# A change to a kernel

A Trainium2 kernel in raw Bass. Each change is traced through the code before it is run; then its result is given, and at the end why.

## The inputs

From the reference program:

~~~python
kernel_name = 'mk_xattn_seq_d1_seqx_r8_172d52'
_drawn_inputs = setup_inputs
def setup_inputs(seed: int=0):
    np.random.seed(seed)
    _w = jnp.asarray
    def _rec_inputs():
        import jax
        import jax.numpy as jnp
        _rk = jax.random.key(seed)
        x = 7.22e-05 + 1 * jax.random.normal(jax.random.fold_in(_rk, 1), (8, 100, 128), jnp.float32)
        _lenS = 100 - jax.random.randint(jax.random.fold_in(_rk, 7), (8,), 0, max(1, 100 // 4) + 1, jnp.int32)
        _lenS2 = 1444 - jax.random.randint(jax.random.fold_in(_rk, 8), (8,), 0, max(1, 1444 // 4) + 1, jnp.int32)
        _ctx_1024P = jax.random.normal(jax.random.fold_in(_rk, 11), (8, 16, 128), jnp.float32)
        _ctx_1024c = jax.random.dirichlet(jax.random.fold_in(_rk, 511), 0.3 * jnp.ones((16,), jnp.float32), (8, 1444))
        _ctx_1024t = jnp.einsum('bsk,bkd->bsd', _ctx_1024c, _ctx_1024P)
        _ctx_1024t = _ctx_1024t * jax.lax.rsqrt(jnp.mean(jnp.square(_ctx_1024t)) + 1e-12) * 0.953939
        ctx_1024 = 4.13588e-05 + 0.999923 * (_ctx_1024t + 0.3 * jax.random.normal(jax.random.fold_in(_rk, 611), (8, 1444, 128), jnp.float32))
        return (x, ctx_1024)
    x, ctx_1024 = _rec_inputs()
    def _L0_xattn_setup():
        import jax, jax.numpy as jnp
        import numpy as np
        N_HEAD, M_DIM, K_DIM, V_DIM = (16, 128, 64, 64)
        LN_EPS = 1e-05
        key = jax.random.key(seed)
        ks = jax.random.split(key, 10)
        B, L = (4, 256)
        q = jax.random.normal(ks[0], (B, L, M_DIM), dtype=jnp.float32)
        k = jax.random.normal(ks[1], (B, L, M_DIM), dtype=jnp.float32)
        v = jax.random.normal(ks[2], (B, L, M_DIM), dtype=jnp.float32)
        s = 1.0 / np.sqrt(M_DIM)
        W_qs = jax.random.normal(ks[3], (M_DIM, N_HEAD * K_DIM), dtype=jnp.float32) * s
        W_ks = jax.random.normal(ks[4], (M_DIM, N_HEAD * K_DIM), dtype=jnp.float32) * s
        W_vs = jax.random.normal(ks[5], (M_DIM, N_HEAD * V_DIM), dtype=jnp.float32) * s
        fc_w = jax.random.normal(ks[6], (N_HEAD * V_DIM, M_DIM), dtype=jnp.float32) * (1.0 / np.sqrt(N_HEAD * V_DIM))
        fc_b = jnp.zeros((M_DIM,), dtype=jnp.float32)
        ln_g = jnp.ones((M_DIM,), dtype=jnp.float32)
        ln_b = jnp.zeros((M_DIM,), dtype=jnp.float32)
        return {'q': q, 'k': k, 'v': v, 'W_qs': W_qs, 'W_ks': W_ks, 'W_vs': W_vs, 'fc_w': fc_w, 'fc_b': fc_b, 'ln_g': ln_g, 'ln_b': ln_b}
    _L0_xattn_all = _L0_xattn_setup()
    _L0_xattn_in = {k: v for k, v in _L0_xattn_all.items() if k in ('W_qs', 'W_ks', 'W_vs', 'fc_w', 'fc_b', 'ln_g', 'ln_b')}
    del _L0_xattn_all
    return {'x': x, 'ctx_1024': ctx_1024, 'L0_xattn_W_qs': _L0_xattn_in['W_qs'], 'L0_xattn_W_ks': _L0_xattn_in['W_ks'], 'L0_xattn_W_vs': _L0_xattn_in['W_vs'], 'L0_xattn_fc_w': _L0_xattn_in['fc_w'], 'L0_xattn_fc_b': _L0_xattn_in['fc_b'], 'L0_xattn_ln_g': _L0_xattn_in['ln_g'], 'L0_xattn_ln_b': _L0_xattn_in['ln_b']}
def setup_inputs(seed=0):
    import zlib
    import numpy as np
    out = dict(_drawn_inputs(seed))
    spreads = {'L0_xattn_fc_b': (0.0, 0.1), 'L0_xattn_ln_g': (1.0, 0.2), 'L0_xattn_ln_b': (0.0, 0.1)}
    factors = {}
    for name, (base, spread) in spreads.items():
        noise = np.random.default_rng([zlib.crc32(name.encode()), seed]).standard_normal(out[name].shape)
        drawn = base * np.exp(spread * noise) if base else spread * noise
        out[name] = jnp.asarray(drawn.astype(out[name].dtype))
    for name, factor in factors.items():
        out[name] = (out[name] * factor).astype(out[name].dtype)
    return out
~~~

## The kernel

This version passes the check below. Parts that the changes do not touch are left out, as marked.

~~~python
from contextlib import ExitStack
import concourse.bass as bass
from concourse import mybir
F32 = mybir.dt.float32
F32R = mybir.dt.float32r
ALU = mybir.AluOpType
ACT = mybir.ActivationFunctionType
AX = mybir.AxisListType
P = 128
HEADS = 16
WARM_UP = 8
KD = 64
TEMPERATURE = float(KD) ** 0.5
LN_EPS = 1e-5
SLOTS = 12
CHUNKS = 3
CS = SLOTS // CHUNKS
QG = 4
RING = 5
TBANKS = 2
GROUPS = [range(0, 3), range(3, 6), range(6, 9), range(9, 13)]
NG = len(GROUPS)
SIDE = {2: [("q", 0)], 4: [("proj", 0)], 5: [("ctxT", 0)], 6: [("q", 1)], 7: [("ctxT", 1)], 8: [("q", 2)],
        9: [("ctxT", 2)], 11: [("q", 3)]}
NEXT = ("q", "ctxT")
PREV = ("proj",)
def cross_attention(nc, x, ctx, w_q, w_k, w_v, fc_w, fc_b, ln_g, ln_b, out):
    B, Q, D = x.shape
    K = ctx.shape[1]
    V = fc_w.shape[1]
    ROWS = HEADS * Q
    TILES = -(-ROWS // P)
    PAIRS = HEADS * KD // P
    FULL, REST = divmod(K, SLOTS)
    assert D == P and V == P and Q <= P and REST == CS and TILES == GROUPS[-1].stop
    def keys_on(c):
        return FULL + 1 if c == 0 else FULL
    WIDTH = [CS * keys_on(c) for c in range(CHUNKS)]
    START = [sum(WIDTH[:c]) for c in range(CHUNKS)]
    assert sum(WIDTH) == K and max(WIDTH) <= 512
    def rows(t):
        return min(P, ROWS - P * t)
    def group_of(t):
        return next(g for g in range(NG) if t in GROUPS[g])
    def group_rows(g):
        return sum(rows(t) for t in GROUPS[g])
    NC = CHUNKS * TILES
    QBLOCKS = HEADS // QG
    QB = QG * Q
    def q_block_of(t):
        return (P * t + rows(t) - 1) // QB
    def step_entries(t):
        scores = [("s", t + 1, c) for c in range(CHUNKS)]
        side = [(kind, t, n) for kind, n in SIDE.get(t, [])]
        return side + scores if t == TILES - 1 else scores + side
    order = [e for t in range(TILES) for e in step_entries(t)]
    short = -len(order) % RING
    rounds = [RING - 1] * short + [RING] * ((len(order) - short * (RING - 1)) // RING)
    bank_of = dict(zip(order, [bank for r in rounds for bank in range(r)], strict=True))
    early = ([("xT", 0), ("wqT", 0), ("wkT", 0), ("A", 0), ("A", 1)] + [("ctxT", c) for c in range(CHUNKS)]
             + [("q", 0)] + [("s", 0, c) for c in range(CHUNKS)]
             + [("q", 1), ("wqT", 1), ("wkT", 1), ("A", 2), ("A", 3), ("q", 2), ("q", 3), ("xT", 1)])
    LATE = {0: [("wvT", 0), ("wvT", 1)], 1: [("M", 0), ("M", 1)], 2: [("M", 2), ("M", 3)]}
    late = [e for t in LATE for e in LATE[t]]
    PRODUCT = {}
    for g in range(NG):
        each = SLOTS // len(GROUPS[g])
        for i, t in enumerate(GROUPS[g]):
            PRODUCT[t] = range(each * i, each * i + each)
    EARLY = RING + TBANKS + 1
    early_bank = {e: n % EARLY for n, e in enumerate(early)}
    def copied(e):
        return sum(f[0] not in ("s", "q", "ctxT") for f in early[:early.index(e) + 1])
    with ExitStack() as stack:
        def sb(name, shape, dt=F32):
            return stack.enter_context(nc.sbuf_tensor(name, shape, dt))
        def sem(name):
            return stack.enter_context(nc.semaphore(name))
        ident = sb("ident", [P, P])
        recip_line = nc.dram_tensor("recip_line", [NG, 512], F32, kind="Internal").ap()
        zeros = sb("zeros", [P, P])
# ... lines 82 to 99 left out
        A = sb("A", [P, HEADS, P])
        M = sb("M", [P, HEADS, P])
        xT = sb("xT", [P, B * Q])
        x_in = sb("x_in", [Q, B, P])
        x_res = sb("x_res", [Q, B, P])
        w_in = sb("w_in", [P, HEADS * KD])
        wk_in = sb("wk_in", [P, HEADS * KD])
        wT = sb("wT", [P, PAIRS, P])
        wkT = sb("wkT", [P, PAIRS, P])
        fc_in = sb("fc_in", [P, PAIRS, P])
# ... lines 110 to 118 left out
        ring = [stack.enter_context(nc.psum_tensor(f"ring{i}", [P, 512], F32)) for i in range(RING)]
        tbank = [stack.enter_context(nc.psum_tensor(f"tbank{i}", [P, CS, P], F32)) for i in range(TBANKS)]
        pv = stack.enter_context(nc.psum_tensor("pv", [P, 512], F32))
        early_banks = ring + [bank[:, :, :].rearrange("p s r -> p (s r)") for bank in tbank] + [pv]
        ident_zeroed, ident_ready = sem("ident_zeroed"), sem("ident_ready")
        filler_set = sem("filler_set")
        x_loaded, wq_loaded, wk_loaded, wv_loaded = sem("x_loaded"), sem("wq_loaded"), sem("wk_loaded"), sem("wv_loaded")
        fc_loaded, rows_loaded, ctx_loaded = sem("fc_loaded"), sem("rows_loaded"), sem("ctx_loaded")
        zeros_set = sem("zeros_set")
        early_filled, early_copied = sem("early_filled"), sem("early_copied")
        late_filled, late_copied = sem("late_filled"), sem("late_copied")
        x_res_ready = sem("x_res_ready")
        scores_ready = sem("scores_ready")
        chunk_max = sem("chunk_max")
# ... lines 133 to 143 left out
        q_ready, q_hi_done, q_lo_done = sem("q_ready"), sem("q_hi_done"), sem("q_lo_done")
# ... lines 145 to 157 left out
        def side_work(t, first, last):
            return [(kind, n) for kind, n in SIDE.get(t, []) if in_batch(kind, first, last)]
        def there(e, first, last):
            if e[0] == "s":
                return not (last and e[1] == TILES)
            return in_batch(e[0], first, last)
        def read_out(e, b):
            kind, t, n = e
            if kind == "s":
                return exp_done, b * NC + (CHUNKS * t + n + 1)
            if kind == "q":
                return q_lo_done, b * QBLOCKS + (QBLOCKS + n + 1)
            if kind == "ctxT":
                return ctxT_lo_done, b * CHUNKS + (CHUNKS + n + 1)
            return y_ready, b
        def early_read_out(e):
            if e[0] in ("s", "q", "ctxT"):
                n = e[2] if e[0] == "s" else e[1]
                return {"s": exp_done, "q": q_lo_done, "ctxT": ctxT_lo_done}[e[0]], n + 1
            return early_copied, copied(e)
        def bank_free(e, b, first, last):
            bank = bank_of[e]
            before = [f for f in order[:order.index(e)] if bank_of[f] == bank and there(f, first, last)]
            if before:
                return read_out(before[-1], b)
            if first:
                return early_read_out([f for f in early if early_bank[f] == bank][-1])
            return read_out([f for f in order if bank_of[f] == bank][-1], b - 1)
        block = stack.enter_context(nc.Block())
        def load_ctx(sp, b):
            sp.dma_start(ctx_in[0:FULL, :, :],
                         ctx[b, 0:SLOTS * FULL, :].rearrange("(p s) d -> p s d", s=SLOTS)).then_inc(ctx_loaded, 16)
            sp.dma_start(ctx_in[FULL:FULL + 1, 0:CS, :],
                         ctx[b, SLOTS * FULL:K, :].rearrange("(p s) d -> p s d", s=CS)).then_inc(ctx_loaded, 16)
        @block.sync
        def _(sp):
            sp.dma_start(x_in[:, :, :], x.rearrange("b q d -> q b d")).then_inc(x_loaded, 16)
            sp.dma_start(w_in[:, :], w_q).then_inc(wq_loaded, 16)
            sp.dma_start(fc_in[:, :, :], fc_w.rearrange("(n p) d -> p n d", p=P)).then_inc(fc_loaded, 16)
            sp.wait_ge(early_filled, copied(("wqT", 1)))
            sp.dma_start(w_in[:, :], w_v).then_inc(wv_loaded, 16)
            def spread_reciprocals(b, g, first):
                n = len(GROUPS[g])
                sp.wait_ge(recip_ready, b * NG + g + 1)
                sp.dma_start(recip_line[g, 0:P * n].rearrange("(p t) -> p t", t=n),
                             recip[:, GROUPS[g].start:GROUPS[g].stop]).then_inc(recip_stored, 16)
                sp.wait_ge(recip_stored, b * 16 * NG + 16 * (g + 1))
                if not (first and g == 0):
                    sp.wait_ge(attended_done, b * NG + g)
# ... lines 207 to 222 left out
        def _(pool):
            pool.memset(ident[:, :], 0.0).then_inc(ident_zeroed, 1)
            pool.wait_ge(ident_zeroed, 1)
            pool.affine_select(out=ident[:, :], in_=ident[:, :], compare_op=ALU.not_equal, fill=1.0, base=0,
                               pattern=[[-1, P]], channel_multiplier=1).then_inc(ident_ready, 1)
            pool.memset(one[:, :, :], 1.0).then_inc(filler_set, 1)
            for part in (q_hi, q_lo):
                pool.memset(part[:, ROWS:TILES * P].bitcast(F32), 0.0).then_inc(filler_set, 1)
            def body(b, first, last):
                if first:
                    pool.wait_ge(filler_set, 1)
                pool.wait_ge(ctx_loaded, b * 32 + 32)
                for c in range(CHUNKS):
                    part = (slice(0, keys_on(c)), slice(CS * c, CS * c + CS))
                    if not first:
                        pool.wait_ge(pv_done, b * NG * CHUNKS + (c + 1 - CHUNKS))
                    pool.tensor_tensor(ctx_hi[part], ctx_in[part],
                                       one[0:keys_on(c), :, :].broadcast_to([keys_on(c), CS, P]), ALU.mult).then_inc(ctx_hi_done, 1)
                    pool.wait_ge(ctx_hi_done, b * CHUNKS + c + 1)
                    pool.tensor_tensor(ctx_lo[part], ctx_in[part], ctx_hi[part].bitcast(F32), ALU.subtract)\
                        .then_inc(ctx_lo_done, 1)
                if first:
                    pool.wait_ge(x_loaded, 16)
                    pool.wait_ge(rows_loaded, 48)
                    pool.tensor_tensor(x_res[:, :, :], x_in[:, :, :],
                                       rows_in[:, 0:1, :].broadcast_to([Q, B, P]), ALU.add).then_inc(x_res_ready, 1)
            batches(pool, body)
        @block.tensor
        def _(pe):
# ... lines 252 to 258 left out
            def transpose_ctx(dst, c):
                n = keys_on(c)
                for i in range(CS):
                    last = pe.transpose(dst[:, n * i:n * i + n], ctx_in[0:n, CS * c + i, :], ident[0:n, 0:n])
                last.then_inc(ctxT_ready, 1)
            def project_queries(dst, b, n):
                for i in range(QG):
                    last = pe.matmul(dst[:, Q * i:Q * i + Q], A[:, QG * n + i, :], xT[:, bass.ds(b * Q, Q)],
                                     start=True, stop=True)
                last.then_inc(q_ready, 1)
            def transpose_w(dst, source, n):
                for i in range(4):
                    pair = 4 * n + i
                    last = pe.transpose(dst[:, P * i:P * i + P], source[:, P * pair:P * pair + P], ident[:, :])
                return last
            def merge(dst, right, n):
                for i in range(4):
                    h = 8 * (n // 2) + 2 * i + n % 2
                    half = slice(KD * (h % 2), KD * (h % 2) + KD)
                    last = pe.matmul(dst[:, P * i:P * i + P], wT[half, h // 2, :], right[half, h // 2, :],
                                     start=True, stop=True)
                return last
            pe.wait_ge(zeros_set, 1)
            for _ in range(WARM_UP):
                pe.matmul(pv[:, 0:P], zeros[:, :], zeros[:, :], start=True, stop=True)
            pe.wait_ge(ident_ready, 1)
            for n, e in enumerate(early):
                dst = early_banks[early_bank[e]]
                if n >= EARLY:
                    pe.wait_ge(*early_read_out(early[n - EARLY]))
                kind = e[0]
                if kind == "xT":
                    pe.wait_ge(x_loaded, 16)
                    for i in range(B // 2):
                        last = pe.transpose(dst[:, Q * i:Q * i + Q], x_in[:, B // 2 * e[1] + i, :], ident[0:Q, 0:Q])
                    last.then_inc(early_filled, 1)
                elif kind in ("wqT", "wkT"):
                    pe.wait_ge(wq_loaded if kind == "wqT" else wk_loaded, 16)
                    transpose_w(dst, w_in if kind == "wqT" else wk_in, e[1]).then_inc(early_filled, 1)
                elif kind == "A":
                    pe.wait_ge(early_copied, copied(("wkT", e[1] // 2)))
                    merge(dst, wkT, e[1]).then_inc(early_filled, 1)
                elif kind == "ctxT":
                    pe.wait_ge(ctx_loaded, 32)
                    transpose_ctx(dst, e[1])
                elif kind == "q":
                    pe.wait_ge(early_copied, copied(("A", 2 * (e[1] // 2) + 1)))
                    project_queries(dst, 0, e[1])
                else:
                    pe.wait_ge(ctxT_lo_done, e[2] + 1)
                    pe.wait_ge(q_lo_done, 1)
                    pe.wait_ge(filler_set, 3)
                    scores(dst, 0, 0, e[2])
            def make_M(e):
                n = late.index(e)
                if n:
                    pe.wait_ge(late_copied, n)
                if e[0] == "wvT":
                    pe.wait_ge(wv_loaded, 16)
                    transpose_w(pv, w_in, e[1]).then_inc(late_filled, 1)
                else:
                    pe.wait_ge(fc_loaded, 16)
                    merge(pv, fc_in, e[1]).then_inc(late_filled, 1)
            def body(b, first, last):
                def next_scores(t, c):
                    e = ("s", t + 1, c)
                    dst = ring[bank_of[e]]
                    pe.wait_ge(*bank_free(e, b, first, last))
                    ahead = t == TILES - 1
                    tile, at = (0, b + 1) if ahead else (t + 1, b)
                    if c == 0:
                        pe.wait_ge(q_lo_done, at * 4 + q_block_of(tile) + 1)
                    if ahead:
                        pe.wait_ge(ctxT_lo_done, at * CHUNKS + c + 1)
                    scores(dst, at % 2, tile, c)
                def transpose_weights(t, c):
                    k = CHUNKS * t + c
                    n = keys_on(c)
                    dst = tbank[k % TBANKS]
                    pe.wait_ge(exp_done, b * NC + k + 1)
                    if first and k < TBANKS:
                        pe.wait_ge(early_copied, copied(early[-1]))
                        pe.wait_ge(q_lo_done, QBLOCKS)
                    else:
                        pe.wait_ge(wt_lo_done, b * NC + (k - TBANKS + 1 if k >= TBANKS else -((NC - 1 - k) % TBANKS)))
                    for i in range(CS):
                        at = START[c] + n * i
                        done = pe.transpose(dst[0:n, i, :], weights[:, t % 2, at:at + n], ident[:, :])
                    done.then_inc(wt_ready, 1)
                def side(t, kind, n):
                    dst = ring[bank_of[kind, t, n]]
                    pe.wait_ge(*bank_free((kind, t, n), b, first, last))
                    if kind == "q":
                        project_queries(dst, b + 1, n)
                    elif kind == "ctxT":
                        pe.wait_ge(ctx_loaded, b * 32 + 64)
                        transpose_ctx(dst, n)
                    else:
                        pe.wait_ge(attended_done, b * NG)
                        project_out(dst, 0, HEADS)
                def context_product(t):
# ... lines 360 to 363 left out
                    for s in slots:
                        c = s // CS
                        if s == slots.start or s % CS == 0:
                            pe.wait_ge(wt_lo_done, b * NC + CHUNKS * (GROUPS[g].start - 1) + c + 1)
                            if g == 1:
                                pe.wait_ge(ctx_lo_done, b * CHUNKS + c + 1)
                        if s == 0 and not (first and g == 1):
                            pe.wait_ge(attended_done, b * NG + g - 1)
                        product(g - 1 if g else NG - 1, s)
                for t in range(TILES):
# ... lines 374 to 377 left out
                    for c in range(CHUNKS):
                        if ahead:
                            next_scores(t, c)
                        transpose_weights(t, c)
                        if first and t in LATE and c < len(LATE[t]):
                            make_M(LATE[t][c])
                    if t < TILES - 1:
                        for kind, n in side_work(t, first, last):
                            side(t, kind, n)
# ... lines 387 to 414 left out
            project_out(ring[1], early_heads, HEADS)
        @block.scalar
        def _(act):
            act.dma_start(wk_in[:, :], w_k).then_inc(wk_loaded, 16)
            load_ctx(act, 0)
            for n, row in enumerate((fc_b, ln_g, ln_b)):
                act.dma_start(rows_in[:, n, :], row.rearrange("(a d) -> a d", a=1).broadcast_to([Q, P]))\
                  .then_inc(rows_loaded, 16)
            def exp_chunk(src, b, t, c):
                act.activation(weights[:, t % 2, START[c]:START[c] + WIDTH[c]], src[:, 0:WIDTH[c]], ACT.Exp,
                               bias=neg_max[:, t:t + 1], accum_out=row_sum[:, t, c:c + 1]).then_inc(exp_done, 1)
            def q_high(src, b, n):
                act.wait_ge(q_ready, b * 4 + n + 1)
                act.activation(q_hi[:, QB * n:QB * n + QB], src[:, 0:QB], ACT.Copy).then_inc(q_hi_done, 1)
            def ctxT_high(src, b, c):
                act.wait_ge(ctxT_ready, b * CHUNKS + c + 1)
                act.activation(ctxT_hi[:, b % 2, START[c]:START[c] + WIDTH[c]], src[:, 0:WIDTH[c]], ACT.Copy)\
                   .then_inc(ctxT_hi_done, 1)
            for n, e in enumerate(early):
                src = early_banks[early_bank[e]]
                if e[0] == "q":
                    q_high(src, 0, e[1])
                elif e[0] == "ctxT":
                    ctxT_high(src, 0, e[1])
                elif e[0] == "s":
                    if e[2] == 0:
                        act.wait_ge(max_ready, 1)
                    exp_chunk(src, 0, 0, e[2])
            def side(b, t, first, last):
                for kind, n in side_work(t, first, last):
                    src = ring[bank_of[kind, t, n]]
                    if kind == "q":
                        q_high(src, b + 1, n)
                    elif kind == "ctxT":
                        ctxT_high(src, b + 1, n)
            def body(b, first, last):
                for t in range(TILES):
# ... lines 452 to 456 left out
                    for c in range(CHUNKS):
                        k = CHUNKS * t + c
                        n = keys_on(c)
                        act.wait_ge(wt_ready, b * NC + k + 1)
                        if not (first and g < 2):
                            act.wait_ge(pv_done, (b * NG + (g - 2)) * CHUNKS + c + 1)
                        act.activation(wt_hi[g % 2][0:n, CS * c:CS * c + CS, at:at + r],
                                       tbank[k % TBANKS][0:n, :, 0:r], ACT.Copy).then_inc(wt_hi_done, 1)
                    if not (last and t == TILES - 1):
                        tile, bb = (0, b + 1) if t == TILES - 1 else (t + 1, b)
                        act.wait_ge(max_ready, bb * TILES + tile + 1)
                        for c in range(CHUNKS):
                            e = ("s", t + 1, c)
                            src = ring[bank_of[e]]
                            if tile == 0:
                                act.wait_ge(wt_ready, bb * NC + (c + 1 - CHUNKS))
                            exp_chunk(src, bb, tile, c)
                    if t < TILES - 1:
                        side(b, t, first, last)
            batches(act, body)
            act.activation(unused[:, :], one[0:Q, 0, :], ACT.Sqrt)
            act.wait_ge(var_ready, B)
            act.activation(std[:, :], var[:, :], ACT.Sqrt).then_inc(std_ready, 1)
        @block.vector
        def _(dve):
            def chunk_maximum(src, b, t, c):
                dve.wait_ge(scores_ready, b * NC + (CHUNKS * t + c + 1))
                dve.tensor_reduce(mx[:, t, c:c + 1], src[:, 0:WIDTH[c]], AX.X, ALU.max).then_inc(chunk_max, 1)
            def tile_maximum(b, t):
                dve.wait_ge(chunk_max, b * NC + CHUNKS * (t + 1))
                dve.tensor_reduce(neg_max[:, t:t + 1], mx[:, t, :], AX.X, ALU.max, negate=True)\
                   .then_inc(max_ready, 1)
            def q_low(src, b, n):
                part = slice(QB * n, QB * n + QB)
                dve.wait_ge(q_hi_done, b * 4 + n + 1)
                dve.tensor_tensor(q_lo[:, part], src[:, 0:QB], q_hi[:, part].bitcast(F32), ALU.subtract)\
                   .then_inc(q_lo_done, 1)
# ... lines 494 to 513 left out
            def normalise(src, b, count):
# ... lines 515 to 522 left out
                dve.scalar_tensor_tensor(y[:, :], centred[:, :], 1.0, centred[:, :], ALU.mult, ALU.mult,
                                         accum_out=squares[:, :]).then_inc(squares_ready, 1)
                dve.tensor_tensor(z[:, b, :], centred[:, :], rows_in[:, 1, :], ALU.mult).then_inc(z_ready, 1)
                dve.wait_ge(squares_ready, count)
                dve.tensor_scalar(var[:, bass.ds(b, 1)], squares[:, :], 1.0 / V, LN_EPS, ALU.mult, ALU.add)\
                   .then_inc(var_ready, 1)
            def copy_w(dst, src, n):
                return dve.tensor_copy(dst[:, 4 * n:4 * n + 4, :], src[:, :].rearrange("p (h d) -> p h d", h=4))
            def copy_merged(dst, src, n, scale):
                h = 8 * (n // 2) + n % 2
                return dve.tensor_scalar(dst[:, h:h + 7:2, :], src[:, :].rearrange("p (h d) -> p h d", h=4),
                                         scale, None, ALU.mult)
            def copy_late(e):
                dve.wait_ge(late_filled, late.index(e) + 1)
                copy = copy_w(wT, pv, e[1]) if e[0] == "wvT" else copy_merged(M, pv, e[1], 1.0)
                copy.then_inc(late_copied, 1)
            dve.memset(zeros[:, :], 0.0).then_inc(zeros_set, 1)
            for n, e in enumerate(early):
                src = early_banks[early_bank[e]]
                if e[0] == "q":
                    q_low(src, 0, e[1])
                elif e[0] == "ctxT":
                    ctxT_low(src, 0, e[1])
                elif e[0] == "s":
                    chunk_maximum(src, 0, 0, e[2])
                    if e[2] == CHUNKS - 1:
                        tile_maximum(0, 0)
                else:
                    dve.wait_ge(early_filled, copied(e))
                    if e[0] == "xT":
                        w = B // 2 * Q
                        copy = dve.tensor_copy(xT[:, w * e[1]:w * e[1] + w], src[:, 0:w])
                    elif e[0] == "A":
                        copy = copy_merged(A, src, e[1], 1.0 / TEMPERATURE)
                    else:
                        copy = copy_w(wT if e[0] == "wqT" else wkT, src, e[1])
                    copy.then_inc(early_copied, 1)
            def side(b, t, first, last):
                for step in [t - 1, t] if t == TILES - 1 else [t - 1] if t else []:
                    for kind, n in side_work(step, first, last):
                        src = ring[bank_of[kind, step, n]]
                        if kind == "q":
                            q_low(src, b + 1, n)
                        elif kind == "ctxT":
                            ctxT_low(src, b + 1, n)
                        else:
                            normalise(src, b - 1, b)
            def body(b, first, last):
                for t in range(TILES):
# ... lines 572 to 579 left out
                    def next_maximum(c):
                        if last and t == TILES - 1:
                            return
                        tile, bb = (0, b + 1) if t == TILES - 1 else (t + 1, b)
                        chunk_maximum(ring[bank_of["s", t + 1, c]], bb, tile, c)
                        if c == CHUNKS - 1:
                            tile_maximum(bb, tile)
                    def low_half(c):
                        k = CHUNKS * t + c
                        n = keys_on(c)
                        hi = wt_hi[g % 2][0:n, CS * c:CS * c + CS, at:at + r]
                        dve.wait_ge(wt_hi_done, b * NC + k + 1)
                        dve.tensor_tensor(wt_lo[g % 2][0:n, CS * c:CS * c + CS, at:at + r],
                                          tbank[k % TBANKS][0:n, :, 0:r], hi.bitcast(F32), ALU.subtract)\
                           .then_inc(wt_lo_done, 1)
                    next_maximum(0)
                    low_half(0)
                    next_maximum(1)
                    if first and t in LATE:
                        copy_late(LATE[t][0])
                    if t == TILES - 1:
                        side(b, t, first, last)
                    next_maximum(2)
                    low_half(1)
                    if first and t in LATE:
                        copy_late(LATE[t][1])
                    if t < TILES - 1:
                        side(b, t, first, last)
                    low_half(2)
                    if t == GROUPS[g].stop - 1:
                        tiles = slice(GROUPS[g].start, GROUPS[g].stop)
                        dve.wait_ge(exp_done, b * NC + CHUNKS * GROUPS[g].stop)
                        dve.tensor_reduce(total[:, tiles], row_sum[:, tiles, :], AX.X, ALU.add).then_inc(total_ready, 1)
                        dve.wait_ge(total_ready, b * NG + g + 1)
# ... lines 614 to 627 left out
_INS = ["x", "ctx_1024", "L0_xattn_W_qs", "L0_xattn_W_ks", "L0_xattn_W_vs", "L0_xattn_fc_w", "L0_xattn_fc_b",
        "L0_xattn_ln_g", "L0_xattn_ln_b"]
def kernel(**inputs):
# ... lines 631 to 636 left out
    for name in _INS:
        a = _np.ascontiguousarray(inputs[name])
        arrays[f"in_{name}_dram"] = a
        args.append(nc.dram_tensor(f"in_{name}_dram", a.shape, _mybir.dt.from_np(a.dtype), kind="ExternalInput").ap())
    shape = inputs["x"].shape
    args.append(nc.dram_tensor("out_0_dram", shape, _mybir.dt.float32, kind="ExternalOutput").ap())
# ... lines 643 to 646 left out
~~~

## The check

Each version is built for the chip and then run in the instruction-level simulator with its race detector on. The run must end, and the outputs must be finite and agree with the reference within bounds. A version can fail by a data race, a semaphore race, a deadlock, NaN or inf, wrong values, a read of memory that it has not written, or a refusal by the build. The simulator fills memory that was never written with NaN and refuses most reads of bytes that still belong to an earlier tile. The race detector takes semaphore waits and drains, with what follows from them, as order. Queue order serves between TensorE's matmuls and transposes, except in the row-tile case below; on another engine it does not order a compute instruction's write after an earlier compute instruction's read, whatever the distance. It also counts as data races, when nothing orders them, two engines on one PSUM bank and 32-partition quadrant, reads included; two matmuls from different row tiles of one tiling mode into one bank and quadrant; and two Pool instructions in which different Q7 cores both read or both write the same 16 partitions, the cores being counted from each operand's start partition. A wait on an engine's compute instruction covers its earlier compute instructions. Most reads of SBUF or PSUM bytes last written under another tensor's name are refused, padding included.

## Change 1, to the kernel above

~~~diff
--- before.py
+++ after.py
@@ -9,6 +9,7 @@
 P = 128
 HEADS = 16
 WARM_UP = 8
+WARM = {}
 KD = 64
 TEMPERATURE = float(KD) ** 0.5
 LN_EPS = 1e-5
@@ -31,6 +32,7 @@
     ROWS = HEADS * Q
     TILES = -(-ROWS // P)
     PAIRS = HEADS * KD // P
+    WHALF = HEADS * KD // 2
     FULL, REST = divmod(K, SLOTS)
     assert D == P and V == P and Q <= P and REST == CS and TILES == GROUPS[-1].stop
     def keys_on(c):
@@ -57,20 +59,39 @@
     short = -len(order) % RING
     rounds = [RING - 1] * short + [RING] * ((len(order) - short * (RING - 1)) // RING)
     bank_of = dict(zip(order, [bank for r in rounds for bank in range(r)], strict=True))
-    early = ([("xT", 0), ("wqT", 0), ("wkT", 0), ("A", 0), ("A", 1)] + [("ctxT", c) for c in range(CHUNKS)]
-             + [("q", 0)] + [("s", 0, c) for c in range(CHUNKS)]
-             + [("q", 1), ("wqT", 1), ("wkT", 1), ("A", 2), ("A", 3), ("q", 2), ("q", 3), ("xT", 1)])
-    LATE = {0: [("wvT", 0), ("wvT", 1)], 1: [("M", 0), ("M", 1)], 2: [("M", 2), ("M", 3)]}
-    late = [e for t in LATE for e in LATE[t]]
+    early = ([("wqT", 0), ("wkT", 0), ("xT", 0), ("A", 0), ("A", 1)] + [("ctxT", c) for c in range(CHUNKS)]
+             + [("q", 0), ("wqT", 1), ("wkT", 1)] + [("s", 0, c) for c in range(CHUNKS)]
+             + [("A", 2), ("A", 3), ("q", 1)])
+    LATE = {(0, 0): [("wvT", 0)], (0, 1): [("wvT", 1)], (0, 2): [("q", 2)],
+            (1, 0): [("M", 0)], (1, 1): [("M", 1)], (1, 2): [("q", 3)],
+            (2, 0): [("M", 2)], (2, 1): [("M", 3)], (2, 2): [("xT", 1)]}
+    late = [e for key in LATE for e in LATE[key]]
+    LATE_STEPS = GROUPS[0].stop
+    BY_ACT = [("wkT", 0), ("A", 1), ("wkT", 1), ("A", 3), ("wvT", 1), ("M", 0), ("M", 2)]
+    plain = [e for e in early + late if e[0] not in ("s", "q", "ctxT")]
+    PV_BANK, T_BANK = RING, RING + 1
+    first_order, start_bank = list(early), {}
+    for t in range(LATE_STEPS):
+        for c in range(CHUNKS):
+            first_order += [("s", t + 1, c), ("t", t, c)] + LATE[t, c]
+        first_order += [e for e in step_entries(t)[CHUNKS:] if e[0] not in PREV]
+    rest = [e for t in range(LATE_STEPS, TILES) for e in step_entries(t) if e[0] not in PREV]
+    next_use = {bank: min(len(first_order) + n for n, e in enumerate(rest) if bank_of[e] == bank) for bank in range(RING)}
+    next_use |= {PV_BANK: len(first_order)} | {T_BANK + i: len(first_order) for i in range(TBANKS)}
+    for n in reversed(range(len(first_order))):
+        e = first_order[n]
+        choice = ([T_BANK + (CHUNKS * e[1] + e[2]) % TBANKS] if e[0] == "t" else
+                  [bank for bank in next_use if n >= len(early) and bank < T_BANK or n < len(early) and bank != PV_BANK])
+        start_bank[e] = max(choice, key=lambda bank: next_use[bank])
+        next_use[start_bank[e]] = n
+    first_order += rest
     PRODUCT = {}
     for g in range(NG):
         each = SLOTS // len(GROUPS[g])
         for i, t in enumerate(GROUPS[g]):
             PRODUCT[t] = range(each * i, each * i + each)
-    EARLY = RING + TBANKS + 1
-    early_bank = {e: n % EARLY for n, e in enumerate(early)}
-    def copied(e):
-        return sum(f[0] not in ("s", "q", "ctxT") for f in early[:early.index(e) + 1])
+    def filled(e):
+        return plain.index(e) + 1
     with ExitStack() as stack:
         def sb(name, shape, dt=F32):
             return stack.enter_context(nc.sbuf_tensor(name, shape, dt))
@@ -119,14 +140,14 @@
         ring = [stack.enter_context(nc.psum_tensor(f"ring{i}", [P, 512], F32)) for i in range(RING)]
         tbank = [stack.enter_context(nc.psum_tensor(f"tbank{i}", [P, CS, P], F32)) for i in range(TBANKS)]
         pv = stack.enter_context(nc.psum_tensor("pv", [P, 512], F32))
-        early_banks = ring + [bank[:, :, :].rearrange("p s r -> p (s r)") for bank in tbank] + [pv]
+        banks = ring + [pv] + [bank[:, :, :].rearrange("p s r -> p (s r)") for bank in tbank]
         ident_zeroed, ident_ready = sem("ident_zeroed"), sem("ident_ready")
         filler_set = sem("filler_set")
         x_loaded, wq_loaded, wk_loaded, wv_loaded = sem("x_loaded"), sem("wq_loaded"), sem("wk_loaded"), sem("wv_loaded")
         fc_loaded, rows_loaded, ctx_loaded = sem("fc_loaded"), sem("rows_loaded"), sem("ctx_loaded")
         zeros_set = sem("zeros_set")
-        early_filled, early_copied = sem("early_filled"), sem("early_copied")
-        late_filled, late_copied = sem("late_filled"), sem("late_copied")
+        start_filled = sem("start_filled")
+        start_copied, start_copied_act = sem("start_copied"), sem("start_copied_act")
         x_res_ready = sem("x_res_ready")
         scores_ready = sem("scores_ready")
         chunk_max = sem("chunk_max")
@@ -170,19 +191,36 @@
             if kind == "ctxT":
                 return ctxT_lo_done, b * CHUNKS + (CHUNKS + n + 1)
             return y_ready, b
-        def early_read_out(e):
+        def copied(e):
+            by_act = e in BY_ACT
+            mine = [f for f in plain if (f in BY_ACT) == by_act]
+            return (start_copied_act if by_act else start_copied), mine.index(e) + 1
+        def start_read_out(e):
             if e[0] in ("s", "q", "ctxT"):
-                n = e[2] if e[0] == "s" else e[1]
+                n = CHUNKS * e[1] + e[2] if e[0] == "s" else e[1]
                 return {"s": exp_done, "q": q_lo_done, "ctxT": ctxT_lo_done}[e[0]], n + 1
-            return early_copied, copied(e)
+            return copied(e)
+        def bank(e, first):
+            return banks[start_bank.get(e, bank_of.get(e)) if first else bank_of[e]]
         def bank_free(e, b, first, last):
-            bank = bank_of[e]
-            before = [f for f in order[:order.index(e)] if bank_of[f] == bank and there(f, first, last)]
+            if first:
+                where = start_bank.get(e, bank_of.get(e))
+                before = [f for f in first_order[:first_order.index(e)]
+                          if start_bank.get(f, bank_of.get(f)) == where]
+                if not before:
+                    return None
+                f = before[-1]
+                return start_read_out(f) if len(f) == 2 or f[0] == "s" else read_out(f, b)
+            before = [f for f in order[:order.index(e)] if bank_of[f] == bank_of[e] and there(f, first, last)]
             if before:
                 return read_out(before[-1], b)
-            if first:
-                return early_read_out([f for f in early if early_bank[f] == bank][-1])
-            return read_out([f for f in order if bank_of[f] == bank][-1], b - 1)
+            return read_out([f for f in order if bank_of[f] == bank_of[e]][-1], b - 1)
+        def place(e):
+            kind, n = e
+            if kind in ("A", "M"):
+                h = 8 * (n // 2) + n % 2
+                return ((A, 1.0 / TEMPERATURE) if kind == "A" else (M, 1.0))[0][:, h:h + 7:2, :], 1.0 / TEMPERATURE if kind == "A" else 1.0
+            return (wkT if kind == "wkT" else wT)[:, 4 * n:4 * n + 4, :], 1.0
         block = stack.enter_context(nc.Block())
         def load_ctx(sp, b):
             sp.dma_start(ctx_in[0:FULL, :, :],
@@ -191,10 +229,11 @@
                          ctx[b, SLOTS * FULL:K, :].rearrange("(p s) d -> p s d", s=CS)).then_inc(ctx_loaded, 16)
         @block.sync
         def _(sp):
+            sp.dma_start(w_in[:, 0:WHALF], w_q[:, 0:WHALF]).then_inc(wq_loaded, 16)
             sp.dma_start(x_in[:, :, :], x.rearrange("b q d -> q b d")).then_inc(x_loaded, 16)
-            sp.dma_start(w_in[:, :], w_q).then_inc(wq_loaded, 16)
+            sp.dma_start(w_in[:, WHALF:], w_q[:, WHALF:]).then_inc(wq_loaded, 16)
             sp.dma_start(fc_in[:, :, :], fc_w.rearrange("(n p) d -> p n d", p=P)).then_inc(fc_loaded, 16)
-            sp.wait_ge(early_filled, copied(("wqT", 1)))
+            sp.wait_ge(start_filled, filled(("wqT", 1)))
             sp.dma_start(w_in[:, :], w_v).then_inc(wv_loaded, 16)
             def spread_reciprocals(b, g, first):
                 n = len(GROUPS[g])
@@ -278,51 +317,58 @@
                     last = pe.matmul(dst[:, P * i:P * i + P], wT[half, h // 2, :], right[half, h // 2, :],
                                      start=True, stop=True)
                 return last
-            pe.wait_ge(zeros_set, 1)
-            for _ in range(WARM_UP):
-                pe.matmul(pv[:, 0:P], zeros[:, :], zeros[:, :], start=True, stop=True)
-            pe.wait_ge(ident_ready, 1)
-            for n, e in enumerate(early):
-                dst = early_banks[early_bank[e]]
-                if n >= EARLY:
-                    pe.wait_ge(*early_read_out(early[n - EARLY]))
-                kind = e[0]
+            def keep_warm(n):
+                for _ in range(n):
+                    pe.matmul(pv[:, 0:P], zeros[:, :], zeros[:, :], start=True, stop=True)
+            def start(e):
+                dst = banks[start_bank[e]]
+                free = bank_free(e, 0, True, False)
+                if free:
+                    pe.wait_ge(*free)
+                kind, n = e[0], e[1]
                 if kind == "xT":
                     pe.wait_ge(x_loaded, 16)
                     for i in range(B // 2):
-                        last = pe.transpose(dst[:, Q * i:Q * i + Q], x_in[:, B // 2 * e[1] + i, :], ident[0:Q, 0:Q])
-                    last.then_inc(early_filled, 1)
-                elif kind in ("wqT", "wkT"):
-                    pe.wait_ge(wq_loaded if kind == "wqT" else wk_loaded, 16)
-                    transpose_w(dst, w_in if kind == "wqT" else wk_in, e[1]).then_inc(early_filled, 1)
+                        done = pe.transpose(dst[:, Q * i:Q * i + Q], x_in[:, B // 2 * n + i, :], ident[0:Q, 0:Q])
+                elif kind in ("wqT", "wkT", "wvT"):
+                    if kind == "wvT":
+                        pe.wait_ge(wv_loaded, 16)
+                    else:
+                        pe.wait_ge(wq_loaded if kind == "wqT" else wk_loaded, 16 * n + 16)
+                    done = transpose_w(dst, wk_in if kind == "wkT" else w_in, n)
                 elif kind == "A":
-                    pe.wait_ge(early_copied, copied(("wkT", e[1] // 2)))
-                    merge(dst, wkT, e[1]).then_inc(early_filled, 1)
+                    pe.wait_ge(*copied(("wqT", n // 2)))
+                    pe.wait_ge(*copied(("wkT", n // 2)))
+                    done = merge(dst, wkT, n)
+                elif kind == "M":
+                    pe.wait_ge(fc_loaded, 16)
+                    pe.wait_ge(*copied(("wvT", n // 2)))
+                    done = merge(dst, fc_in, n)
                 elif kind == "ctxT":
                     pe.wait_ge(ctx_loaded, 32)
-                    transpose_ctx(dst, e[1])
+                    transpose_ctx(dst, n)
                 elif kind == "q":
-                    pe.wait_ge(early_copied, copied(("A", 2 * (e[1] // 2) + 1)))
-                    project_queries(dst, 0, e[1])
+                    pe.wait_ge(*copied(("xT", 0)))
+                    pe.wait_ge(*copied(("A", 2 * (n // 2))))
+                    pe.wait_ge(*copied(("A", 2 * (n // 2) + 1)))
+                    project_queries(dst, 0, n)
                 else:
                     pe.wait_ge(ctxT_lo_done, e[2] + 1)
                     pe.wait_ge(q_lo_done, 1)
                     pe.wait_ge(filler_set, 3)
                     scores(dst, 0, 0, e[2])
-            def make_M(e):
-                n = late.index(e)
-                if n:
-                    pe.wait_ge(late_copied, n)
-                if e[0] == "wvT":
-                    pe.wait_ge(wv_loaded, 16)
-                    transpose_w(pv, w_in, e[1]).then_inc(late_filled, 1)
-                else:
-                    pe.wait_ge(fc_loaded, 16)
-                    merge(pv, fc_in, e[1]).then_inc(late_filled, 1)
+                if kind not in ("ctxT", "q", "s"):
+                    done.then_inc(start_filled, 1)
+            pe.wait_ge(zeros_set, 1)
+            keep_warm(WARM_UP)
+            pe.wait_ge(ident_ready, 1)
+            for e in early:
+                keep_warm(WARM.get(e, 0))
+                start(e)
             def body(b, first, last):
                 def next_scores(t, c):
                     e = ("s", t + 1, c)
-                    dst = ring[bank_of[e]]
+                    dst = bank(e, first)
                     pe.wait_ge(*bank_free(e, b, first, last))
                     ahead = t == TILES - 1
                     tile, at = (0, b + 1) if ahead else (t + 1, b)
@@ -337,8 +383,9 @@
                     dst = tbank[k % TBANKS]
                     pe.wait_ge(exp_done, b * NC + k + 1)
                     if first and k < TBANKS:
-                        pe.wait_ge(early_copied, copied(early[-1]))
-                        pe.wait_ge(q_lo_done, QBLOCKS)
+                        free = bank_free(("t", t, c), b, first, last)
+                        if free:
+                            pe.wait_ge(*free)
                     else:
                         pe.wait_ge(wt_lo_done, b * NC + (k - TBANKS + 1 if k >= TBANKS else -((NC - 1 - k) % TBANKS)))
                     for i in range(CS):
@@ -346,7 +393,7 @@
                         done = pe.transpose(dst[0:n, i, :], weights[:, t % 2, at:at + n], ident[:, :])
                     done.then_inc(wt_ready, 1)
                 def side(t, kind, n):
-                    dst = ring[bank_of[kind, t, n]]
+                    dst = bank((kind, t, n), first)
                     pe.wait_ge(*bank_free((kind, t, n), b, first, last))
                     if kind == "q":
                         project_queries(dst, b + 1, n)
@@ -367,7 +414,9 @@
                             pe.wait_ge(wt_lo_done, b * NC + CHUNKS * (GROUPS[g].start - 1) + c + 1)
                             if g == 1:
                                 pe.wait_ge(ctx_lo_done, b * CHUNKS + c + 1)
-                        if s == 0 and not (first and g == 1):
+                        if s == 0 and first and g == 1:
+                            pe.wait_ge(*start_read_out([e for e in first_order if start_bank.get(e) == PV_BANK][-1]))
+                        elif s == 0:
                             pe.wait_ge(attended_done, b * NG + g - 1)
                         product(g - 1 if g else NG - 1, s)
                 for t in range(TILES):
@@ -379,8 +428,9 @@
                         if ahead:
                             next_scores(t, c)
                         transpose_weights(t, c)
-                        if first and t in LATE and c < len(LATE[t]):
-                            make_M(LATE[t][c])
+                        if first:
+                            for e in LATE.get((t, c), []):
+                                start(e)
                     if t < TILES - 1:
                         for kind, n in side_work(t, first, last):
                             side(t, kind, n)
@@ -415,8 +465,9 @@
             project_out(ring[1], early_heads, HEADS)
         @block.scalar
         def _(act):
-            act.dma_start(wk_in[:, :], w_k).then_inc(wk_loaded, 16)
+            act.dma_start(wk_in[:, 0:WHALF], w_k[:, 0:WHALF]).then_inc(wk_loaded, 16)
             load_ctx(act, 0)
+            act.dma_start(wk_in[:, WHALF:], w_k[:, WHALF:]).then_inc(wk_loaded, 16)
             for n, row in enumerate((fc_b, ln_g, ln_b)):
                 act.dma_start(rows_in[:, n, :], row.rearrange("(a d) -> a d", a=1).broadcast_to([Q, P]))\
                   .then_inc(rows_loaded, 16)
@@ -430,8 +481,8 @@
                 act.wait_ge(ctxT_ready, b * CHUNKS + c + 1)
                 act.activation(ctxT_hi[:, b % 2, START[c]:START[c] + WIDTH[c]], src[:, 0:WIDTH[c]], ACT.Copy)\
                    .then_inc(ctxT_hi_done, 1)
-            for n, e in enumerate(early):
-                src = early_banks[early_bank[e]]
+            def start(e):
+                src = banks[start_bank[e]]
                 if e[0] == "q":
                     q_high(src, 0, e[1])
                 elif e[0] == "ctxT":
@@ -440,9 +491,16 @@
                     if e[2] == 0:
                         act.wait_ge(max_ready, 1)
                     exp_chunk(src, 0, 0, e[2])
+                elif e in BY_ACT:
+                    act.wait_ge(start_filled, filled(e))
+                    dst, scale = place(e)
+                    act.activation(dst, src[:, :].rearrange("p (h d) -> p h d", h=4), ACT.Copy, scale=scale)\
+                        .then_inc(start_copied_act, 1)
+            for e in early:
+                start(e)
             def side(b, t, first, last):
                 for kind, n in side_work(t, first, last):
-                    src = ring[bank_of[kind, t, n]]
+                    src = bank((kind, t, n), first)
                     if kind == "q":
                         q_high(src, b + 1, n)
                     elif kind == "ctxT":
@@ -462,15 +520,21 @@
                             act.wait_ge(pv_done, (b * NG + (g - 2)) * CHUNKS + c + 1)
                         act.activation(wt_hi[g % 2][0:n, CS * c:CS * c + CS, at:at + r],
                                        tbank[k % TBANKS][0:n, :, 0:r], ACT.Copy).then_inc(wt_hi_done, 1)
+                        if first and c < CHUNKS - 1:
+                            for e in LATE.get((t, c), []):
+                                start(e)
                     if not (last and t == TILES - 1):
                         tile, bb = (0, b + 1) if t == TILES - 1 else (t + 1, b)
                         act.wait_ge(max_ready, bb * TILES + tile + 1)
                         for c in range(CHUNKS):
                             e = ("s", t + 1, c)
-                            src = ring[bank_of[e]]
+                            src = bank(e, first)
                             if tile == 0:
                                 act.wait_ge(wt_ready, bb * NC + (c + 1 - CHUNKS))
                             exp_chunk(src, bb, tile, c)
+                    if first:
+                        for e in LATE.get((t, CHUNKS - 1), []):
+                            start(e)
                     if t < TILES - 1:
                         side(b, t, first, last)
             batches(act, body)
@@ -526,19 +590,8 @@
                 dve.wait_ge(squares_ready, count)
                 dve.tensor_scalar(var[:, bass.ds(b, 1)], squares[:, :], 1.0 / V, LN_EPS, ALU.mult, ALU.add)\
                    .then_inc(var_ready, 1)
-            def copy_w(dst, src, n):
-                return dve.tensor_copy(dst[:, 4 * n:4 * n + 4, :], src[:, :].rearrange("p (h d) -> p h d", h=4))
-            def copy_merged(dst, src, n, scale):
-                h = 8 * (n // 2) + n % 2
-                return dve.tensor_scalar(dst[:, h:h + 7:2, :], src[:, :].rearrange("p (h d) -> p h d", h=4),
-                                         scale, None, ALU.mult)
-            def copy_late(e):
-                dve.wait_ge(late_filled, late.index(e) + 1)
-                copy = copy_w(wT, pv, e[1]) if e[0] == "wvT" else copy_merged(M, pv, e[1], 1.0)
-                copy.then_inc(late_copied, 1)
-            dve.memset(zeros[:, :], 0.0).then_inc(zeros_set, 1)
-            for n, e in enumerate(early):
-                src = early_banks[early_bank[e]]
+            def start(e):
+                src = banks[start_bank[e]]
                 if e[0] == "q":
                     q_low(src, 0, e[1])
                 elif e[0] == "ctxT":
@@ -547,20 +600,26 @@
                     chunk_maximum(src, 0, 0, e[2])
                     if e[2] == CHUNKS - 1:
                         tile_maximum(0, 0)
-                else:
-                    dve.wait_ge(early_filled, copied(e))
+                elif e not in BY_ACT:
+                    dve.wait_ge(start_filled, filled(e))
                     if e[0] == "xT":
                         w = B // 2 * Q
                         copy = dve.tensor_copy(xT[:, w * e[1]:w * e[1] + w], src[:, 0:w])
-                    elif e[0] == "A":
-                        copy = copy_merged(A, src, e[1], 1.0 / TEMPERATURE)
                     else:
-                        copy = copy_w(wT if e[0] == "wqT" else wkT, src, e[1])
-                    copy.then_inc(early_copied, 1)
+                        dst, scale = place(e)
+                        copy = dve.tensor_scalar(dst, src[:, :].rearrange("p (h d) -> p h d", h=4), scale, None,
+                                                 ALU.mult)
+                    copy.then_inc(start_copied, 1)
+            dve.memset(zeros[:, :], 0.0).then_inc(zeros_set, 1)
+            for e in early:
+                start(e)
             def side(b, t, first, last):
+                if first:
+                    for e in LATE.get((t - 1, CHUNKS - 1), []):
+                        start(e)
                 for step in [t - 1, t] if t == TILES - 1 else [t - 1] if t else []:
                     for kind, n in side_work(step, first, last):
-                        src = ring[bank_of[kind, step, n]]
+                        src = bank((kind, step, n), first)
                         if kind == "q":
                             q_low(src, b + 1, n)
                         elif kind == "ctxT":
@@ -581,7 +640,7 @@
                         if last and t == TILES - 1:
                             return
                         tile, bb = (0, b + 1) if t == TILES - 1 else (t + 1, b)
-                        chunk_maximum(ring[bank_of["s", t + 1, c]], bb, tile, c)
+                        chunk_maximum(bank(("s", t + 1, c), first), bb, tile, c)
                         if c == CHUNKS - 1:
                             tile_maximum(bb, tile)
                     def low_half(c):
@@ -595,14 +654,16 @@
                     next_maximum(0)
                     low_half(0)
                     next_maximum(1)
-                    if first and t in LATE:
-                        copy_late(LATE[t][0])
+                    if first:
+                        for e in LATE.get((t, 0), []):
+                            start(e)
                     if t == TILES - 1:
                         side(b, t, first, last)
                     next_maximum(2)
                     low_half(1)
-                    if first and t in LATE:
-                        copy_late(LATE[t][1])
+                    if first:
+                        for e in LATE.get((t, 1), []):
+                            start(e)
                     if t < TILES - 1:
                         side(b, t, first, last)
                     low_half(2)
~~~

### Trace

1. The diff, hunk by hunk.
   - Constants: `WARM = {}` and `WHALF = 512`.
   - Tables: `early` is reordered and loses q2, q3 and xT1. `LATE` is keyed by (t, c). `BY_ACT`, `plain`, `first_order` and `start_bank` are new.
   - `banks` puts pv at index 5 and the tbanks at 6 and 7.
   - Semaphores: `start_filled`, `start_copied` and `start_copied_act` replace the early and late pairs.
   - Helpers: `copied`, `start_read_out`, `bank`, `bank_free`, `place`.
   - SP: w_q is loaded in two halves, both on `wq_loaded`. The w_v load waits on `start_filled`.
   - PE: `keep_warm`, `start`, new free waits for scores, tbank, side and pv, and late work after each chunk.
   - ACT: w_k is loaded in two halves on `wk_loaded`. ACT also takes seven PSUM copies.
   - DVE: `start` replaces the copy helpers, and late work is placed after low halves and in `side`.

2. `order` has 47 entries, so `short` is 3 and the rounds are 4,4,4 and seven 5s. Hence s(4,0..2) use banks 2,3,0, s(5,0..2) use 1,2,3, and s(7,0) is the first on bank 4. `first_order` before `rest` has 17 early entries and 28 later ones, 45 in all. `next_use` starts as 0:47, 1:48, 2:45, 3:46, 4:55, 5:45, 6:45, 7:45.

3. Running the reversed loop by hand.
   - Late part: (q,2,0)=4, xT1=1, s32=0, M3=3, s31=2, M2=5, s30=4, q3=1, s22=0, M1=3, s21=2, M0=5, s20=4, q2=1, s12=0, wvT1=3, s11=2, wvT0=5, s10=4. The t entries alternate 6 and 7.
   - Early part: q1=1, A3=0, A2=3, s02=7, s01=2, s00=6, wkT1=4, wqT1=1, q0=0, ctxT2=3, ctxT1=7, ctxT0=2, A1=6, A0=4, xT0=1, wkT0=0, wqT0=3.

4. Could tile 0's scores deadlock, since exp needs all three maxima? They use banks 6, 2 and 7. These wait for A1, ctxT0 and ctxT1, all copied earlier in every engine's list. No cycle.

5. Free waits in the body. s10 on bank 4 waits for wkT1 (`start_copied_act` 3). t00 on bank 6 waits for `exp_done` 1. wvT0 on pv gets None, since only PE's warm-up wrote that bank, on the same full-row tile. s11 waits for `exp_done` 2, t01 for `exp_done` 3, wvT1 for A2, s12 for A3, and q2 for `q_lo_done` 2. Each reader is issued earlier on ACT or DVE.

6. Does q2 or q3 close a loop? At t=0 ACT runs the exps of tile 1 and then q2 high. DVE runs q2 low in `side` at t=1, after `low_half(1)`. PE's q3 waits for `q_lo_done` 3 after t12, which that DVE step does not need. xT1 waits for `q_lo_done` 4 in the same way at t=2. Tile 3 is the first to need block 1 (511//400), whose q1 is early. Tile 6 is the first to need block 2. No deadlock.

7. Counts. `filled` follows `plain`, which is PE's issue order. ACT's copies come as wkT0, A1, wkT1, A3, wvT1, M0, M2, values 1 to 7. DVE's are wqT0, xT0, A0, wqT1, A2, wvT0, M1, M3, xT1, values 1 to 9. Each semaphore is incremented by one engine, in order.

8. Split copies. wvT1 is written to wT by ACT over bytes DVE wrote as wqT1. ACT waits for PE's wvT1 fill, which follows A2's wait on wqT1 and the reads by A2 and A3, so the chain orders it. M0 waits for wvT0 explicitly. The q entries wait for both A halves, one on each engine. ACT and DVE may both read PSUM and write fp32 SBUF, and the shapes are [128, 4, 128] on both sides. The strided head slice `h:h + 7:2` has four entries.

9. pv handover. For first and g == 1 the last pv entry is M2, so PE waits for `start_copied_act` 7 before `product`. The body of `product` is left out. xT's second half is first needed for batch 4. s(5,0) on bank 1 already waits for xT1's copy. After t=2, banks follow `bank_of`, so batch 1's lookup into the previous batch agrees. (q,2,0) on bank 4 is freed before s(7,0) by `q_lo_done` 5.

10. Overwriting w_in with w_v: SP waits for `start_filled` 6, the wqT1 fill. By then PE has read both halves, and it waited for `wq_loaded` 32 before reading the second. Ordered.

11. The split loads. SP issues `w_in[:, 0:WHALF]` with `.then_inc(wq_loaded, 16)`, then x, then `w_in[:, WHALF:]` with another `.then_inc(wq_loaded, 16)`. No wait stands between them. PE waits with `pe.wait_ge(wq_loaded ..., 16 * n + 16)`, so wqT0 waits for 16 and wqT1 for 32. Can 16 be reached without the first load being complete? The Trainium skill's DMA page says each DMA's 16 counts come from up to 16 engines finishing independently. It adds that with two DMAs in flight on one semaphore a wait for 16·(k+1) can pass before DMA k has landed. Twelve counts from the first half and four from the second also give 16.

12. Does queue order or the x load between them close this? The same skill page says completion is not FIFO per issuing engine, and each SDMA engine may run ahead of another. The x load has its own semaphore and nobody waits for it on SP. The second half's issue depends on nothing PE does, so both are outstanding when PE waits for 16. Nothing closes it for `wq_loaded`.

13. The same holds for `wk_loaded`: ACT issues half 0, two ctx loads and half 1 without a wait, and wkT0 waits for 16. The other grouped loads differ. `ctx_loaded` is waited at 32 after two loads and `rows_loaded` at 48 after three, so those waits need every increment. The old code had one load on each of `wq_loaded` and `wk_loaded`, so 16 was the full count there too.

14. Effect: PE's transpose for wqT0 reads `w_in[:, 0:512]` while part of it may not have landed. In the usual timing the first half lands first, so values would probably be right and the fault would appear as a report about the wait. It is met at PE's first weight wait, before any other suspect place. The root is a wait at 16 that increments of two loads can meet.

15. Weighing: banks, counts, handovers and engine orders close. The one open fault is the partial wait on a semaphore shared by two outstanding DMAs, on both `wq_loaded` and `wk_loaded`. It is present on every schedule as a missing guarantee. The forecast is a semaphore race. The remaining doubt is whether the detector treats loads from one queue as ordered.

Verdict before the run: it fails with a semaphore race (chance of passing: 20 in 100).

### Result

The version failed with a semaphore race.

~~~text
SemaphoreRace: PE (I-263) waits for semaphore $104 wq_loaded >= 16, which can be met by SP (I-52) (incremented it to 16) and also by SP (I-54) (incremented it to 32): on hardware the wait may pass after either.
~~~

## Trying a fix

Steps 11 to 13 already found this: PE (I-263) waits for `wq_loaded` >= 16, while SP (I-52) and SP (I-54) are the two halves of w_q. The same slip stands on `wk_loaded`. Each second half needs its own semaphore, waited on at 16; the split then remains.

~~~diff
--- before.py
+++ after.py
@@ -146,4 +146,5 @@
         x_loaded, wq_loaded, wk_loaded, wv_loaded = sem("x_loaded"), sem("wq_loaded"), sem("wk_loaded"), sem("wv_loaded")
         fc_loaded, rows_loaded, ctx_loaded = sem("fc_loaded"), sem("rows_loaded"), sem("ctx_loaded")
+        wq_rest_loaded, wk_rest_loaded = sem("wq_rest_loaded"), sem("wk_rest_loaded")
         zeros_set = sem("zeros_set")
         start_filled = sem("start_filled")
@@ -232,5 +233,5 @@
             sp.dma_start(w_in[:, 0:WHALF], w_q[:, 0:WHALF]).then_inc(wq_loaded, 16)
             sp.dma_start(x_in[:, :, :], x.rearrange("b q d -> q b d")).then_inc(x_loaded, 16)
-            sp.dma_start(w_in[:, WHALF:], w_q[:, WHALF:]).then_inc(wq_loaded, 16)
+            sp.dma_start(w_in[:, WHALF:], w_q[:, WHALF:]).then_inc(wq_rest_loaded, 16)
             sp.dma_start(fc_in[:, :, :], fc_w.rearrange("(n p) d -> p n d", p=P)).then_inc(fc_loaded, 16)
             sp.wait_ge(start_filled, filled(("wqT", 1)))
@@ -335,5 +336,6 @@
                         pe.wait_ge(wv_loaded, 16)
                     else:
-                        pe.wait_ge(wq_loaded if kind == "wqT" else wk_loaded, 16 * n + 16)
+                        halves = (wq_loaded, wq_rest_loaded) if kind == "wqT" else (wk_loaded, wk_rest_loaded)
+                        pe.wait_ge(halves[n], 16)
                     done = transpose_w(dst, wk_in if kind == "wkT" else w_in, n)
                 elif kind == "A":
@@ -468,5 +470,5 @@
             act.dma_start(wk_in[:, 0:WHALF], w_k[:, 0:WHALF]).then_inc(wk_loaded, 16)
             load_ctx(act, 0)
-            act.dma_start(wk_in[:, WHALF:], w_k[:, WHALF:]).then_inc(wk_loaded, 16)
+            act.dma_start(wk_in[:, WHALF:], w_k[:, WHALF:]).then_inc(wk_rest_loaded, 16)
             for n, row in enumerate((fc_b, ln_g, ln_b)):
                 act.dma_start(rows_in[:, n, :], row.rearrange("(a d) -> a d", a=1).broadcast_to([Q, P]))\
~~~

Each of the four semaphores now receives one load's 16 counts, so a wait for 16 needs that whole load. `transpose_w` with n = 0 reads columns 0 to 511 and with n = 1 columns 512 to 1023, matching the halves. PE waits for both w_q halves before the fill that releases the w_v load. Two more semaphores are a small cost. The larger risk is a hidden second fault in the new bank handovers, though their printed waits close. Chance of passing: 84 in 100.

The patched version passed the check.

The run confirms that the patched version passes the check; it was not run on a chip. The patch cures the fault. No order is added beyond each half's own load, and the split loads stay, as does the overlap they allow; the price is two more semaphores. The message named `wq_loaded`, and no run tested the `wk_loaded` hunk alone, so its need rests on the code.

## Why change 1 failed

A count of 16 proves that one load has landed only where no other load in flight with it adds to the same semaphore. With several in flight together on one semaphore, a wait on that semaphore proves it only if it asks for the sum of all their counts, as the waits on `ctx_loaded` and `rows_loaded` do. The rule comes from the Trainium skill's DMA page, which has each DMA's counts posted by engines that finish independently. In the original kernel one load on each weight semaphore protected these waits.

A chip can be harmed: that page reports stale partitions on trn2 when two DMAs in flight share a semaphore. Stale weights in this kernel are not run.

The trace in hindsight. The forecast was right. Step 11 decided it by setting the two increments of 16 beside a wait for 16, and step 12 ruled out queue order and the x load as protection. Step 14 placed the report at PE's first weight wait, which fits the semaphore named.

One remark in step 2 is false as written: in `order` the first entry on bank 4 is `("proj", 4, 0)`, and s(7,0) is the first there only in `rest`, which leaves `PREV` out. The value 4:55 is right, since `next_use` is built from `rest`, and nothing later depends on the remark.

The result settles the doubt of step 15 for this wait: the checker does not take the counts of the two `w_q` loads from one queue as ordered. The patched version keeps the bank schedule and the split copies, so those pass the check too. Step 9 rested partly on left-out lines, as it says of `product`.

To carry over. When a change splits one DMA load into several on the same semaphore and waits for a partial count, check whether the later load is ordered after that wait, or after the counts of the loads that the wait is for. If it is ordered after neither, give each load its own semaphore, make the wait ask for the full total, or add one of those orders.
